# A change to a kernel

A Trainium2 kernel in raw Bass for eight cores. Each change is traced through the code before it is run; then its result is given, and at the end why.

## The inputs

From the reference program:

~~~python
kernel_name = 'mk_adaln_d1_jaxref_2048_d9c8e3'
def setup_inputs(seed: int = 0):
    np.random.seed(seed)
    _w = jnp.asarray
    def _L0_attn_setup():
        import math
        import jax, jax.numpy as jnp
        import numpy as np
        HID = 2048
        H = 16
        HKV = 8
        D = HID // H
        F = D
        SEQ = 2048
        BATCH = 2
        THETA = 10000.0
        def _rotate_half(x):
            x1, x2 = (x[..., :x.shape[-1] // 2], x[..., x.shape[-1] // 2:])
            return jnp.concatenate((-x2, x1), axis=-1)
        def _softmax_kernel(x, R):
            n = jnp.sqrt(jnp.sum(x * x, axis=-1, keepdims=True))
            x = x / jnp.maximum(n, 1e-06)
            p = jnp.einsum('...d,ed->...e', x, R)
            feats = jnp.concatenate([jnp.sin(p), jnp.cos(p)], axis=-1)
            return feats / math.sqrt(F)
        key = jax.random.key(seed)
        ks = jax.random.split(key, 10)
        s = lambda k, shape, scale=0.02: jax.random.normal(k, shape, dtype=jnp.float32) * scale
        return {'hidden_states': jax.random.normal(ks[0], (BATCH, SEQ, HID), dtype=jnp.float32), 'Wq': s(ks[1], (HID, HID)), 'bq': s(ks[2], (HID,)), 'Wk': s(ks[3], (HKV * D, HID)), 'bk': s(ks[4], (HKV * D,)), 'Wv': s(ks[5], (HKV * D, HID)), 'bv': s(ks[6], (HKV * D,)), 'Wo': s(ks[7], (HID, HID)), 'bo': s(ks[8], (HID,)), 'rand_matrix': jax.random.normal(ks[9], (F // 2, D), dtype=jnp.float32)}
    _L0_attn_in = _L0_attn_setup()
    def _L0_ffn_setup():
        import jax, jax.numpy as jnp
        import numpy as np
        DIM = 2048
        HID = 1024
        E = 8
        K = 2
        SHID = HID * 1
        INIT = 0.02
        key = jax.random.key(seed)
        ks = jax.random.split(key, 9)
        return {'x': jax.random.normal(ks[0], (2, 1024, DIM), jnp.float32), 'expert_bias': jnp.zeros((E,), jnp.float32), 'gate_w': jax.random.normal(ks[1], (E, DIM), jnp.float32) * INIT, 'w1': jax.random.normal(ks[2], (E, HID, DIM), jnp.float32) * INIT, 'w2': jax.random.normal(ks[3], (E, DIM, HID), jnp.float32) * INIT, 'w3': jax.random.normal(ks[4], (E, HID, DIM), jnp.float32) * INIT, 'sw1': jax.random.normal(ks[5], (SHID, DIM), jnp.float32) * INIT, 'sw2': jax.random.normal(ks[6], (DIM, SHID), jnp.float32) * INIT, 'sw3': jax.random.normal(ks[7], (SHID, DIM), jnp.float32) * INIT}
    _L0_ffn_in = _L0_ffn_setup()
    _L0_c = _w((lambda *s: np.random.randn(*s).astype(np.float32) * 0.05)(4, 2048))
    _L0_wmod = _w((lambda *s: np.random.randn(*s).astype(np.float32) * 0.05)(2048, 6 * 2048) * (2048 ** -0.5))
    _d = {
        "L0_attn_hidden_states": _L0_attn_in["hidden_states"],
        "L0_attn_Wq": _L0_attn_in["Wq"],
        "L0_attn_bq": _L0_attn_in["bq"],
        "L0_attn_Wk": _L0_attn_in["Wk"],
        "L0_attn_bk": _L0_attn_in["bk"],
        "L0_attn_Wv": _L0_attn_in["Wv"],
        "L0_attn_bv": _L0_attn_in["bv"],
        "L0_attn_Wo": _L0_attn_in["Wo"],
        "L0_attn_bo": _L0_attn_in["bo"],
        "L0_attn_rand_matrix": _L0_attn_in["rand_matrix"],
        "L0_ffn_expert_bias": _L0_ffn_in["expert_bias"],
        "L0_ffn_gate_w": _L0_ffn_in["gate_w"],
        "L0_ffn_w1": _L0_ffn_in["w1"],
        "L0_ffn_w2": _L0_ffn_in["w2"],
        "L0_ffn_w3": _L0_ffn_in["w3"],
        "L0_ffn_sw1": _L0_ffn_in["sw1"],
        "L0_ffn_sw2": _L0_ffn_in["sw2"],
        "L0_ffn_sw3": _L0_ffn_in["sw3"],
        "L0_c": _L0_c,
        "L0_wmod": _L0_wmod,
    }
    _x0 = _d["L0_attn_hidden_states"]
    _d["L0_attn_hidden_states"] = jax.random.normal(jax.random.fold_in(jax.random.key(seed), 1), (4, 2048, 2048), dtype=_x0.dtype)
    del _x0
    return _d
~~~

## The kernel

This version passes the check below. Parts that the changes do not touch are left out, as marked.

~~~python
import contextlib
import numpy as np
import concourse.bass as bass
import concourse.mybir as mybir
from concourse.bass_utils import run_bass_kernel_spmd
F32 = mybir.dt.float32
BF16 = mybir.dt.bfloat16
I32 = mybir.dt.int32
U32 = mybir.dt.uint32
AF = mybir.ActivationFunctionType
ALU = mybir.AluOpType
AX = mybir.AxisListType
# ... lines 13 to 16 left out
S = 2048
# ... lines 18 to 28 left out
def _prep(inputs):
# ... lines 30 to 59 left out
    shared["ebias"] = f32(inputs["L0_ffn_expert_bias"]).reshape(1, 8)
    shared["rt"] = R.T.copy()
    shared["bqc"] = np.ascontiguousarray(f32(inputs["L0_attn_bq"]).reshape(16, 128).T)
    shared["bkc"] = np.ascontiguousarray(f32(inputs["L0_attn_bk"]).reshape(8, 128).T)
    shared["bv"] = f32(inputs["L0_attn_bv"]).reshape(1, 1024)
    shared["bo"] = f32(inputs["L0_attn_bo"]).reshape(1, 2048)
    shared["ident"] = np.eye(128, dtype=np.float32)
# ... lines 67 to 73 left out
    num = np.zeros((128, 80), np.float32)
    num[:, 0:8] = 8.0 - np.arange(8)
    num[:, 8:16] = 128.0 * np.arange(8)
    num[:, 16:38] = 128.0 * np.arange(1, 23)
    num[:, 38:61] = np.arange(23)
    num[:, 61:77] = np.arange(16) % 8
    num[:, 77] = np.arange(128)
    shared["num"] = num
# ... lines 82 to 93 left out
    for core in range(8):
# ... lines 95 to 99 left out
        m["crowp"] = np.ascontiguousarray(c[b].reshape(NIC, 128).T)
# ... lines 101 to 104 left out
NB = 23
GROUPS = [(0, 12), (12, 23)]
WAVES = [(0, 4), (4, 8), (8, 12), (16, 20), (20, 23), (12, 16)]
SETS = [(0, 4), (4, 8), (8, 12), (12, 16), (16, 20), (20, 23)]
NDN = 14
NY = 8
NO = 4
SET_OPS = [0, 1, 2, 3, 4, 6, 8]
# ... lines 113 to 126 stand in the diff
NORM_STEP = {78: 0, 80: 1, 82: 2, 84: 3, 86: 4, 89: 5, 92: 6, 96: 7}
LAST = 100
def qk_unit(s):
    if 0 <= s < 32:
        return s
    if 48 <= s < 64:
        return s - 16
    return None
# ... lines 135 to 140 left out
def row_ops(i):
    return sum(4 if MODS[k] // 4 in (2, 5) else 1 for k in range(8, i))
def col_ops(i):
    return sum(3 if MODS[k] // 4 == 1 else 2 for k in range(i))
# ... lines 145 to 160 left out
def _build():
    nc = bass.Bass("TRN2", target_bir_lowering=False)
    dram = {}
    for name, shape in [
        ("xin", [TOWN, D]), ("xown", [TOWN, D]), ("crowp", [128, 16]),
        ("wqt", [4, 128, NIC, 512]), ("bqc", [128, 16]),
        ("wkt", [2, 128, NIC, 512]), ("bkc", [128, 8]),
        ("wvt", [2, 128, NIC, 512]), ("bv", [1, 1024]),
        ("wot", [4, 128, NIC, 512]), ("bo", [1, 2048]),
        ("wmod", [24, 128, NIC, 512]), ("rt", [128, 64]),
        ("wup", [8, NIC, 128, E, 256]), ("wdn", [4, 8, 128, E, 512]),
        ("tri", [128, 128]), ("num", [128, 80]), ("iota", [128, 128]),
        ("sw1i", [8, 128, NIC, 128]), ("sw3i", [8, 128, NIC, 128]),
        ("sw2i", [8, 128, D]),
        ("gwt", [128, 128]), ("ebias", [1, 8]),
        ("cost", [128, TOWN]), ("sint", [128, TOWN]),
        ("ident", [128, 128]), ("amask", [128, 128]), ("hot", [128, 7]), ("pick", [36, 4]),
    ]:
        dram[name] = nc.dram_tensor(name, shape, F32, kind="ExternalInput").ap()
# ... lines 180 to 186 left out
    with contextlib.ExitStack() as st:
        def sbuf(name, shape, dt):
            return st.enter_context(nc.sbuf_tensor(name, shape, dt))
        def sem(name):
            return st.enter_context(nc.semaphore(name))
# ... lines 192 to 197 left out
        R2 = at("R2", 128, [128, 16384], BF16)
# ... lines 199 to 204 left out
        identf = sbuf("identf", [128, 128], F32)
# ... lines 206 to 213 left out
        numb = sbuf("numb", [128, 80], F32)
# ... lines 215 to 217 left out
        invhl = sbuf("invhl", [128, 2048], BF16)
        hp = sbuf("hp", [128, 12], BF16)
        hot, pick = hp[:, 0:7], hp[0:36, 8:12]
        scolf = sbuf("scolf", [128, 16], F32)
        scol = sbuf("scol", [128, 16], BF16)
        cacol = sbuf("cacol", [128, 16], F32)
        sacol = sbuf("sacol", [128, 16], F32)
        bqc = sbuf("bqcol", [128, 16], F32)
        bkc = sbuf("bkcol", [128, 8], F32)
        bst = sbuf("bst", [128, 24], F32)
        lnc = sbuf("lnc", [128, 64], F32)
        few = sbuf("few", [128, 28], F32)
        gm, ebc, phase = few[:, 0:16], few[:, 16:24], few[:, 24:27]
        pb0 = st.enter_context(nc.psum_tensor("pb0", [128, 2048], F32))
# ... lines 232 to 243 stand in the diff
        col_v = sem("col_v")
        row_v = sem("row_v")
        mod_st = sem("mod_st")
        ln_v = sem("ln_v")
        ln_sqrt = sem("ln_sqrt")
        ln_norm = sem("ln_norm")
        ln_tr = sem("ln_tr")
        xt_a = sem("xt_a")
        xt_v = sem("xt_v")
        aff_a = sem("aff_a")
        aff_v = sem("aff_v")
        u_mm = sem("u_mm")
        u_ev = sem("u_ev")
        u_q = sem("u_q")
        n2_mm = sem("n2_mm")
# ... lines 259 to 326 left out
        rsf = RS[:]
        rsb = RS[:].bitcast(BF16)
        r34f = R34[:]
        r3b = R34[:, 0:8192].bitcast(BF16)
        r4f = R34[:, 8192:16384]
        r4b = R34[:, 8192:16384].bitcast(BF16)
        awb = AW[:]
        hT = R2[:]
# ... lines 335 to 340 stand in the diff
        vtok = r3b[:, 0:8192]
        outT = r3b
        gac = r4f[:, 0:2048]
        qc = [r4b[:, 4096 + i * 512:4096 + (i + 1) * 512] for i in range(7)]
        qs = [r4b[:, 7680 + i * 512:7680 + (i + 1) * 512] for i in range(7)]
        wturn = r4f[:, 5632:6144]
        qb = [r4b[:, 12288:12800], r4b[:, 12800:13312]]
        sq = [r4b[:, 13312:13824], r4b[:, 13824:14336]]
        turn = [r4f[:, 7168:7680], r4f[:, 7680:8192]]
        n2s = invhl[0:4, 1024:2048].bitcast(F32)
# ... lines 351 to 361 stand in the diff
        r2f = R2[:, 8192:16384].bitcast(F32)
        x1s = [rsf[:, 0:2048], rsf[:, 2048:4096], r2f[:, 0:2048], r2f[:, 2048:4096]]
        cb1 = rsf[:, 12288:14336]
        sb = rsf[:, 14336:16384]
        h2tok = invhl[:]
        h2T = rsb[:, 8192:24576]
        gsc, bi, eq, cand, o1, o2 = (modr[:, 64 * i:64 * (i + 1)] for i in range(6))
        selb = modr[:, 384:416].bitcast(BF16)
        rev8, c128, c128m, c23, tile16, lane = (
            numb[:, i:j] for i, j in
# ... lines 372 to 381 left out
        oneh, vals = trig[:], invhl[:, 0:16 * 5 * NB]
        slot3 = slots[:].rearrange("p (b c) -> p b c", c=2)
        hs = R2[:, 0:8192]
        xr = [r2f[:, 0:2048], r2f[:, 2048:4096]]
        sw2 = r3b
# ... lines 387 to 391 left out
        hb = ([R2[:, b * 1024:(b + 1) * 1024] for b in range(16)]
              + [awb[:, 14336:15360], awb[:, 15360:16384]]
              + [trig[:, 0:1024], trig[:, 1024:2048], invhl[:, 0:1024], invhl[:, 1024:2048]]
              + [modr[:].bitcast(BF16)])
        silu = [identf[:], ot[:].bitcast(F32)]
        htile = ([rowsA[:, 128 * i:128 * (i + 1)] for i in range(8)]
                 + [small[:, 128 * i:128 * (i + 1)] for i in range(4)])
        awf = AW[:].bitcast(F32)
        yt = [rsf[:, 12288 + 512 * i:12800 + 512 * i] for i in range(NY)]
        ya, yb, xq = ([awf[:, 1536 * i + 512 * j:1536 * i + 512 * (j + 1)] for i in range(NO)]
                      for j in range(3))
        gs = [awf[:, 6144:6656], awf[:, 6656:7168]]
        def slot(i):
            return awb[:, i * 2048:(i + 1) * 2048]
# ... lines 406 to 416 stand in the diff
                return kfeat.rearrange("p (g h j) -> p g h j", g=64, h=8)[
                    :, 32 * half:32 * half + 32, head, :]
# ... lines 419 to 437 stand in the diff
                    jb = MODS[i]
                    s.wait_ge(row_v, row_ops(i + 1))
                    s.dma_start(dmod[jb // 4:jb // 4 + 1, (jb % 4) * 512:(jb % 4 + 1) * 512],
                                mrow).then_inc(mod_st, 16)
                    if i == 11:
                        s.wait_ge(mod_st, 64)
                        s.wait_ge(u_mm, 1)
                        s.dma_start(gac, dmod[2:3, :].broadcast_to([128, D])).then_inc(gac_ld, 16)
                if 40 <= p < 48:
                    t = p - 40
                    s.wait_ge(u_ev, p + 1)
# ... lines 449 to 457 left out
            s.wait_ge(u_mm, 48)
            s.dma_start(iota, dram["iota"]).then_inc(iota_ld, 16)
            for t in range(4):
                if t == 0:
                    s.wait_ge(a_mm, 16)
                if t == 2:
                    s.wait_ge(u_mm, STEPS)
                s.dma_start(x1s[t], dram["xown"][t * 128:(t + 1) * 128, :]).then_inc(x1_ld[t], 16)
            s.wait_ge(mod_st, 16 * 16)
            s.wait_ge(po_mm, 32)
            s.dma_start(cb1, dmod[4:5, :].broadcast_to([128, D])).then_inc(cbs_ld, 16)
            s.dma_start(sb, dmod[3:4, :].broadcast_to([128, D])).then_inc(cbs_ld, 16)
            for t in range(8):
# ... lines 471 to 474 left out
                if t < 4:
                    s.wait_ge(xn_a, 4 * (t + 1))
                    s.wait_ge(x1_st[t], 16)
                    s.dma_start(x1s[t], dram["xown"][(t + 4) * 128:(t + 5) * 128, :]
# ... lines 479 to 481 left out
            s.dma_start(gb, dmod[5:6, :].broadcast_to([128, D])).then_inc(gb_ld, 16)
# ... lines 483 to 495 left out
            for p in range(4):
# ... lines 497 to 500 left out
                s.dma_start(gs[p % 2], dmod[5:6, p * 512:(p + 1) * 512].broadcast_to([128, 512])
                            ).then_inc(gs_ld[p % 2], 16)
                for b in range(NB):
                    n = p * NB + b
                    s.wait_ge(y_v, n + 1)
                    s.dma_start(yd[p][b * 128:(b + 1) * 128, :], yt[n % NY]).then_inc(y_st[n % NY], 16)
            for i in range(NO):
                s.wait_ge(out_st[i], 16 * (32 // NO))
        def sync_xr(s, t):
            s.wait_ge(x1_st[t % 4], 16 * (t // 4 + 1))
# ... lines 511 to 519 stand in the diff
        def load_blk(g, c):
            name, b = BLOCKS[c]
            dst, done, _ = blk_at[c]
            g.dma_start(dst.rearrange("p (c n) -> p c n", c=NIC), dram[name][b]).then_inc(done, 16)
        def load_wo(g, ob):
            g.dma_start(wo_blk[ob].rearrange("p (c n) -> p c n", c=NIC),
                        dram["wot"][ob]).then_inc(ld_wo[ob], 16)
        def pool_x1(g, w):
            t, ob = wo_tile(w)
            if ob == 0:
                g.wait_ge(x1_ld[t % 4], 16 * (t // 4 + 1))
            g.wait_ge(wo_v, w + 1)
            xsl = x1s[t % 4][:, ob * 512:(ob + 1) * 512]
            g.tensor_tensor(xsl, xsl, evt[w % 2], ALU.add).then_inc(x_add, 1)
        def pool_h2(g, t):
            if t:
                g.wait_ge(t2_mm, 2 * t)
                g.wait_ge(h2_st, 16 * t)
            else:
                g.wait_ge(iv_mm, 48)
            for k in range(4):
                cs = slice(512 * k, 512 * (k + 1))
# ... lines 542 to 547 stand in the diff
            g.dma_start(amaskb, dram["amask"]).then_inc(const_pool, 16)
            g.dma_start(trig[:, 0:1024], dram["cost"]).then_inc(const_pool, 16)
            g.dma_start(trig[:, 1024:2048], dram["sint"]).then_inc(const_pool, 16)
            g.dma_start(hot, dram["hot"]).then_inc(const_pool, 16)
            g.dma_start(pick, dram["pick"]).then_inc(const_pool, 16)
# ... lines 553 to 593 stand in the diff
            load_wo(g, 2)
            for p in range(STEPS, LAST):
                w = p - STEPS
                if w == 7:
                    g.wait_ge(f_sin, 48)
                    load_wo(g, 3)
                if w < 32:
                    pool_x1(g, w)
# ... lines 602 to 604 left out
        def load_sw(g, qi):
            par = qi % 2
            for w, (ld, up, src) in enumerate(((w1_ld, up1, "sw1i"), (w3_ld, up3, "sw3i"))):
# ... lines 608 to 610 left out
                g.dma_start(awb[:, c0:c0 + 4096].rearrange("p (c q n) -> p c q n", c=2, q=NIC),
                            dram[src][2 * qi:2 * qi + 2].rearrange("c p q n -> p c q n")
                            ).then_inc(ld[par], 16)
        def load_up(g, hc, k):
# ... lines 615 to 619 left out
            g.dma_start(ring[k][:].rearrange("p (e n) -> p e n", e=E), dram["wup"][hc, k]
                        ).then_inc(up_ld[k], 16)
        def load_dn(g, p, k):
# ... lines 623 to 625 left out
            g.dma_start(w2r[n % NDN][:].rearrange("p (e n) -> p e n", e=E), dram["wdn"][p, k]
# ... lines 627 to 646 left out
        def pool_moe(g):
# ... lines 648 to 650 left out
            g.dma_start(sw2.rearrange("p (c n) -> p c n", c=8),
                        dram["sw2i"].rearrange("c p n -> p c n")).then_inc(sw2_ld, 16)
# ... lines 653 to 688 left out
        def pe_ln(t, n):
            t.wait_ge(ln_norm, n + 1)
            for q in range(4):
                k = 4 * n + q
                if k >= 4:
                    t.wait_ge(xt_v if k % 2 else xt_a, (k - 4) // 2 + 1)
                for c in range(4):
                    ic = 4 * q + c
                    ins = t.transpose(P[2 + k % 4][:, c * 128:(c + 1) * 128],
                                      rsf[:, n * 2048 + ic * 128:n * 2048 + (ic + 1) * 128], identf[:])
                ins.then_inc(ln_tr, 1)
        def pe_mod_col(t, i):
            half, nth = mod_at(i)
            t.wait_ge(ld_s[half], 16 * nth)
            if i >= 2:
                t.wait_ge(col_v, col_ops(i - 1))
            for kc in range(NIC):
                ins = t.matmul(P[i % 2], scol[:, kc:kc + 1].broadcast_to([128, 128]),
                               slot_s[half][:, kc * 512:(kc + 1) * 512],
                               start=(kc == 0), stop=(kc == NIC - 1))
            ins.then_inc(mod_mm, 1)
        def pe_mod_row(t, i):
            half, nth = mod_at(i)
            t.wait_ge(ld_s[half], 16 * nth)
            t.wait_ge(row_v, row_ops(i))
            for kc in range(NIC):
                ins = t.matmul(P[7][0:1, :], scol[:, kc:kc + 1],
                               slot_s[half][:, kc * 512:(kc + 1) * 512],
                               start=(kc == 0), stop=(kc == NIC - 1))
            ins.then_inc(mod_mm, 1)
# ... lines 719 to 744 left out
            now = SCORES.get(p, [])
            if 1 <= pos <= len(now) - 1:
                pe_av(t, now[pos - 1])
            if pos < len(now):
                pe_score(t, now[pos])
        def pe_proj(t, p):
            c, u = divmod(p, 8)
            w, ld, nth = blk_at[c]
# ... lines 753 to 760 stand in the diff
            for ic in range(NIC):
                if is_v:
                    lhs = hT[:, ic * 1024 + u * 128:ic * 1024 + u * 128 + 128]
                    rhs = w[:, ic * 512:ic * 512 + 512]
# ... lines 765 to 770 stand in the diff
            if is_v:
                ins = t.matmul(P[p % 2], onesr[0:1], rowsA[0:1, (c - 4) * 512:(c - 3) * 512],
                               start=False, stop=True)
            ins.then_inc(u_mm, 1)
# ... lines 775 to 781 stand in the diff
                     start=(u == 0), stop=(u == 3)).then_inc(n2_mm, 1)
        def pe_inv(t, n):
            u, b = n % 4, n // 4
            t.wait_ge(b_v, 4 * b + 4)
            t.wait_ge(iv_ev, n)
            t.matmul(P[4], pick[:, u:u + 1].broadcast_to([36, 128]), inv[b % 2],
                     start=True, stop=True).then_inc(iv_mm, 1)
# ... lines 789 to 802 stand in the diff
                t.wait_ge(u_ev, STEPS)
            elif w == 2:
                t.wait_ge(row_v, row_ops(24))
            else:
                t.wait_ge(wo_v, w - 2)
            if w == 16:
                t.wait_ge(o_ev, 32)
            bank = P[(0, 1, 7)[w % 3]]
            for j in range(NIC):
                t.matmul(bank, outT[:, j * 1024 + tile * 128:j * 1024 + tile * 128 + 128],
# ... lines 813 to 818 stand in the diff
        def pe_ln2(t, n):
            t.wait_ge(h2_p, 4 * n + 4)
            if n:
                t.wait_ge(t2_ev, 2 * n)
            else:
                t.wait_ge(f_v, 3 * 48)
            for half in range(2):
                bank = P[3 + half].bitcast(BF16)
                for c in range(8):
                    ic = 8 * half + c
                    ins = t.transpose(bank[:, c * 128:(c + 1) * 128],
                                      h2tok[:, ic * 128:(ic + 1) * 128], identb[:])
                ins.then_inc(t2_mm, 1)
        def pe_gate(t, n):
# ... lines 833 to 835 left out
            for ic in range(NIC):
                ins = t.matmul(P[2][:, n * 8:(n + 1) * 8],
                               h2T[:, ic * 1024 + n * 128:ic * 1024 + n * 128 + 128],
                               gwtb[:, ic * 8:(ic + 1) * 8], start=(ic == 0), stop=(ic == NIC - 1))
            ins.then_inc(gate_mm, 1)
        def pe_up(t, ld, s, nth, pu, done):
            t.wait_ge(ld, 16 * nth)
            for ic in range(NIC):
                for th in range(2):
                    ins = t.matmul(pu[:, th * 512:(th + 1) * 512],
                                   slot(s)[:, ic * 128:(ic + 1) * 128],
                                   h2T[:, ic * 1024 + th * 512:ic * 1024 + (th + 1) * 512],
                                   start=(ic == 0), stop=(ic == NIC - 1))
            ins.then_inc(done, 1)
        def pe_hg(t, order, n):
# ... lines 851 to 853 left out
            for half in range(2):
# ... lines 855 to 858 left out
                for c in range(8):
                    ic = 8 * half + c
                    ins = t.transpose(bank[:, c * 128:(c + 1) * 128],
                                      hg[b][:, ic * 128:(ic + 1) * 128], identb[:])
                ins.then_inc(hg_mm, 1)
        def pe_set(t, n):
# ... lines 865 to 867 left out
            if n >= 2:
                m, r = divmod(n - 2, 6)
                t.wait_ge(hb_ev, m * SET_OPS[6] + SET_OPS[r + 1])
            else:
                t.wait_ge(hg_ev, 2 * NB)
            bank = P[6 + n % 2].bitcast(BF16)
            for b in range(b0, b1):
                ins = t.transpose(bank[:, (b - b0) * 128:(b - b0 + 1) * 128],
# ... lines 876 to 888 stand in the diff
            for p in range(LAST):
                if qk_unit(p - 6) is not None:
                    pe_inv(t, qk_unit(p - 6))
                if p < STEPS:
                    pe_proj(t, p)
                elif p < STEPS + 32:
                    pe_wo(t, p - STEPS)
                if qk_unit(p - 1) is not None:
                    pe_norm2(t, qk_unit(p - 1))
                if qk_unit(p - 6) is not None:
                    pe_feat(t, qk_unit(p - 6))
                if p in MOD_STEP:
                    pe_mod_row(t, MOD_STEP[p])
# ... lines 902 to 932 left out
            for q in range(32):
                tile, ob = divmod(q, 4)
                if q >= 4:
                    t.wait_ge(sd_g, q - 3)
                for hc in range(8):
                    ins = t.matmul(P[q % 4], hs[:, hc * 1024 + tile * 128:hc * 1024 + tile * 128 + 128],
                                   sw2[:, hc * 2048 + ob * 512:hc * 2048 + ob * 512 + 512],
# ... lines 940 to 950 left out
            for hc in range(8):
                off = pe_offsets(t, regs, hc, 1792)
                for g, (b0, b1) in enumerate(GROUPS):
                    for k in range(NIC):
# ... lines 955 to 958 left out
                        for b in range(b0, b1):
# ... lines 960 to 970 left out
                            elif g == 1 and b == NB - 1:
# ... lines 972 to 1025 left out
        def act_affine(s, q):
            s.wait_ge(col_v, col_ops(5 + q))
# ... lines 1028 to 1030 left out
            for ic in (4 * q, 4 * q + 1):
                s.activation(hT[:, ic * 1024:(ic + 1) * 1024], r34f[:, ic * 1024:(ic + 1) * 1024],
                             AF.Identity, bias=sacol[:, ic:ic + 1],
                             scale=cacol[:, ic:ic + 1]).then_inc(aff_a, 1)
# ... lines 1035 to 1039 left out
            s.copy(outT.rearrange("p (j h g) -> p j h g", j=16, h=16)[
                       :, :, 8 * half:8 * half + 8, 4 * i:4 * i + 4],
                   P[6].rearrange("p (g h j) -> p j h g", g=4, h=8)).then_inc(o_ev, 1)
        def act_proj(s, p):
            c, u = divmod(p, 8)
            s.wait_ge(u_mm, p + 1)
            if c in (4, 5):
                s.copy(vtok[:, u * 1024 + (c - 4) * 512:u * 1024 + (c - 3) * 512],
                       P[p % 2]).then_inc(u_ev, 1)
# ... lines 1049 to 1057 stand in the diff
            s.activation(n2s, P[2][0:4, :], AF.Sqrt).then_inc(n2_rt, 1)
        def act_inv(s, n):
            s.wait_ge(iv_mm, n + 1)
            s.wait_ge(f_v, 3 * n)
            s.copy(wturn, P[4]).then_inc(iv_ev, 1)
        def act_sin(s, n):
            s.wait_ge(f_v, 3 * n + 3)
            s.activation(feat_of(n), turn[n % 2].rearrange("p (g j) -> p g j", g=32), AF.Sin, bias=phase[:, 1:2],
# ... lines 1066 to 1072 left out
                    s.wait_ge(h2_p, 4 * n + k - 1)
                s.activation(y1[k % 2], x1s[n % 4][:, 512 * k:512 * (k + 1)], AF.Identity,
                             bias=lnc[:, c + 4:c + 5], scale=lnc[:, c + 3:c + 4]).then_inc(xn_a, 1)
        def act_t2(s, n):
            for half in range(2):
                s.wait_ge(t2_mm, 2 * n + half + 1)
                s.copy(h2T.rearrange("p (c t) -> p c t", c=NIC)[:, 8 * half:8 * half + 8,
                                                                n * 128:(n + 1) * 128],
# ... lines 1081 to 1087 stand in the diff
                act_norm(s, n)
                act_xt(s, n - 1)
            act_xt(s, 7)
            for q in range(4):
                act_affine(s, q)
            s.wait_ge(const_v, 12)
            for p in range(LAST):
                if p - 1 in SCORES:
# ... lines 1096 to 1099 left out
                if qk_unit(p - 6) is not None:
                    act_inv(s, qk_unit(p - 6))
# ... lines 1102 to 1105 left out
                n = qk_unit(p - 1)
                if n is not None and n % 4 == 3:
                    act_root(s, n // 4)
                if qk_unit(p - 7) is not None:
                    act_sin(s, qk_unit(p - 7))
# ... lines 1111 to 1166 left out
        def act_set(s, n):
# ... lines 1168 to 1175 left out
            if r < 4:
                s.copy(R2[:, b0 * 1024:b1 * 1024].rearrange("p (b c) -> p b c", b=4)[:, :, cs],
                       bank[:, 0:512].rearrange("p (b c) -> p b c", b=4)).then_inc(hb_ev, 1)
            elif r == 4:
# ... lines 1180 to 1183 left out
            else:
                s.copy(invhl[:].rearrange("p (b c) -> p b c", b=2)[:, :, cs],
# ... lines 1186 to 1202 left out
        def dve_ln(v, n):
            v.wait_ge(x_ld[n], 16)
            dve_stats(v, n, rsf[:, n * 2048:(n + 1) * 2048], 8 * n)
            dve_shift(v, n)
        def dve_xt(v, n):
            for q in (1, 3):
                k = 4 * n + q
                v.wait_ge(ln_tr, k + 1)
                v.tensor_copy(xt_dst(n, q),
                              P[2 + k % 4].rearrange("p (c t) -> p c t", c=4)).then_inc(xt_v, 1)
        def dve_col(v, i):
            jb = MODS[i]
            dst = (cacol if jb // 4 == 1 else sacol)[:, (jb % 4) * 4:(jb % 4) * 4 + 4]
            t3 = ctmp.rearrange("p (c k) -> p c k", c=4)
            first = col_ops(i)
            v.wait_ge(mod_mm, i + 1)
            v.tensor_mul(t3, P[i % 2].rearrange("p (c k) -> p c k", c=4),
                         identf[:].unsqueeze(1).broadcast_to([128, 4, 128])).then_inc(col_v, 1)
            v.wait_ge(col_v, first + 1)
            v.reduce_sum(dst, t3, axis=AX.X).then_inc(col_v, 1)
            if jb // 4 == 1:
                v.wait_ge(col_v, first + 2)
                v.tensor_scalar_add(dst, dst, 1.0).then_inc(col_v, 1)
        def dve_affine(v, q):
            v.wait_ge(col_v, col_ops(5 + q))
# ... lines 1228 to 1230 left out
            for ic in (4 * q + 2, 4 * q + 3):
                v.tensor_scalar(hT[:, ic * 1024:(ic + 1) * 1024], r34f[:, ic * 1024:(ic + 1) * 1024],
                                cacol[:, ic:ic + 1], sacol[:, ic:ic + 1],
                                ALU.mult, ALU.add).then_inc(aff_v, 1)
        def dve_row(v, i):
            kind = MODS[i] // 4
            first = row_ops(i)
            g = P[7][0:1, :]
            v.wait_ge(mod_mm, i + 1)
# ... lines 1240 to 1242 left out
            elif kind == 3:
                v.tensor_copy(mrow, g).then_inc(row_v, 1)
            else:
                v.tensor_scalar(sgn, g, 0.0, -0.5, ALU.is_ge, ALU.add).then_inc(row_v, 1)
                v.tensor_scalar(mrow, g, -1.0, 0.25, ALU.mult, ALU.max).then_inc(row_v, 1)
                v.wait_ge(row_v, first + 2)
                v.tensor_tensor(mrow, g, mrow, ALU.max).then_inc(row_v, 1)
                v.wait_ge(row_v, first + 3)
                v.scalar_tensor_tensor(mrow, mrow, 2.0, sgn, ALU.mult, ALU.mult).then_inc(row_v, 1)
        def dve_unit(v, p, n):
            ts = slice((n % 2) * 512, (n % 2) * 512 + 512)
            v.wait_ge(u_ev, p + 1)
            if n >= 7:
# ... lines 1256 to 1264 stand in the diff
            v.tensor_scalar_max(n2s, n2s, 1e-6).then_inc(b_v, 1)
            v.wait_ge(b_v, 4 * b + 1)
            v.reciprocal(n2s, n2s).then_inc(b_v, 1)
            v.wait_ge(b_v, 4 * b + 2)
            if b >= 2:
                v.wait_ge(iv_mm, 4 * (b - 1))
            v.tensor_copy(hi, n2s).then_inc(b_v, 1)
            v.wait_ge(b_v, 4 * b + 3)
            v.tensor_sub(lo, n2s, hi).then_inc(b_v, 1)
        def dve_feat(v, n):
            v.wait_ge(iv_ev, n + 1)
            v.wait_ge(p_mm, n + 1)
            v.tensor_mul(wturn, P[3], wturn).then_inc(f_v, 1)
            v.wait_ge(f_v, 3 * n + 1)
            if n >= 2:
                v.wait_ge(f_sin, n - 1)
            v.tensor_scalar(turn[n % 2], wturn, phase[:, 0:1], ROUND, ALU.add, ALU.add
                            ).then_inc(f_v, 1)
            v.wait_ge(f_v, 3 * n + 2)
            v.scalar_tensor_tensor(turn[n % 2], turn[n % 2], ROUND, wturn,
                                   ALU.subtract, ALU.subtract).then_inc(f_v, 1)
        def dve_mask(v, a):
# ... lines 1287 to 1291 left out
            v.tensor_mul(a16[a % 2].rearrange("p (g c) -> p g c", g=4),
                         P[5].rearrange("p (g c) -> p g c", g=4),
                         amaskb.unsqueeze(1).broadcast_to([128, 4, 128])).then_inc(a_v, 1)
        def dve_wo(v, w):
            tile, ob = wo_tile(w)
# ... lines 1297 to 1299 left out
            elif w == 1:
                v.wait_ge(n2_mm, 48)
            else:
                v.wait_ge(x_add, w - 1)
            v.tensor_mul(evt[w % 2], P[(0, 1, 7)[w % 3]],
                         gac[:, ob * 512:(ob + 1) * 512]).then_inc(wo_v, 1)
# ... lines 1306 to 1315 left out
        def dve_route(v):
            r3 = lambda a: a.rearrange("p (t e) -> p t e", t=8)
            r16 = lambda a: a.rearrange("p (i b) -> p i b", i=16)
            lane23 = lambda a: a.unsqueeze(2).broadcast_to([128, 16, NB])
            best, rev = gm[:, 0:8], gm[:, 8:16]
            last = lambda a, n: a.unsqueeze(2).broadcast_to([128, 8, n])
            v.wait_ge(gate_sg, 1)
            v.tensor_tensor(r3(bi), r3(gsc), ebc.unsqueeze(1).broadcast_to([128, 8, 8]),
                            ALU.add).then_inc(rt_v, 1)
            for c, o in enumerate((o1, o2)):
# ... lines 1326 to 1331 left out
                v.tensor_tensor(r3(cand), r3(eq), rev8.unsqueeze(1).broadcast_to([128, 8, 8]),
# ... lines 1333 to 1355 left out
            v.tensor_tensor(r3(cmpA), last(car[:, 64:72], 8),
                            c128.unsqueeze(1).broadcast_to([128, 8, 8]), ALU.is_gt).then_inc(rt_v, 1)
# ... lines 1358 to 1364 left out
            v.scalar_tensor_tensor(r3(basep), start[:, 0:8].unsqueeze(1).broadcast_to([128, 8, 8]),
# ... lines 1366 to 1375 left out
            v.tensor_tensor(cmpB.rearrange("p (i m) -> p i m", i=16),
                            pAB.unsqueeze(2).broadcast_to([128, 16, 22]),
                            c128m.unsqueeze(1).broadcast_to([128, 16, 22]), ALU.is_ge).then_inc(rt_v, 1)
# ... lines 1379 to 1383 left out
            v.tensor_tensor(r16(inblk), c23.unsqueeze(1).broadcast_to([128, 16, NB]),
# ... lines 1385 to 1390 left out
            v.tensor_tensor(oneh.rearrange("p (i s) -> p i s", i=16),
                            iota.unsqueeze(1).broadcast_to([128, 16, 128]),
                            within.unsqueeze(2).broadcast_to([128, 16, 128]), ALU.is_equal
# ... lines 1394 to 1406 left out
            v.tensor_tensor(e3, c23[0:1].unsqueeze(2).broadcast_to([1, NB, 8]),
                            start[0:1, 1:9].unsqueeze(1).broadcast_to([1, NB, 8]),
# ... lines 1409 to 1415 left out
            v.wait_ge(rt_mm, 2)
            v.wait_ge(rt_v, 58)
            v.tensor_copy(tabS, P[6][:, 128:128 + 5 * NB]).then_inc(slot_v, 1)
            v.wait_ge(slot_v, 1)
            part = lambda q: tabS[:, q * NB:(q + 1) * NB]
            v.scalar_tensor_tensor(slot3[:, :, 0], part(1), 128.0, part(0), ALU.mult, ALU.add
                                   ).then_inc(slot_v, 1)
            v.tensor_add(part(2), part(2), part(3)).then_inc(tab_v, 1)
# ... lines 1424 to 1430 stand in the diff
                v.tensor_scalar_mul(rs[0:64, c:c + 64], rtf[1][0:64], INV2PI).then_inc(const_v, 1)
                v.tensor_scalar_mul(rs[64:128, c:c + 64], rtf[1][64:128], -INV2PI
                                    ).then_inc(const_v, 1)
            v.memset(onesr, 1.0).then_inc(const_v, 1)
            v.memset(invhl[:], 0.0).then_inc(const_v, 1)
            v.memset(phase[0:64, 0:2], 0.0).then_inc(const_v, 1)
# ... lines 1437 to 1453 stand in the diff
            v.wait_ge(const_pool, 16 * 9)
            v.wait_ge(const_v, 12)
            for p in range(LAST):
                if p - 1 in SCORES and len(SCORES[p - 1]) > 2:
                    dve_mask(v, SCORES[p - 1][2])
                for a in SCORES.get(p, [])[:2]:
# ... lines 1460 to 1470 stand in the diff
                    dve_wo(v, p - STEPS)
                if p in NORM_STEP:
                    dve_ln2(v, NORM_STEP[p])
            dve_route(v)
            for hc in range(8):
                v.wait_ge(mo_s, hc + 1)
                v.wait_ge(up3, hc + 1)
                v.tensor_mul(hs[:, hc * 1024:(hc + 1) * 1024], scr,
                             pb1[:, (hc % 2) * 1024:(hc % 2) * 1024 + 1024]).then_inc(mo_h, 1)
            v.wait_ge(gb_ld, 16)
            for q in range(32):
                tile, ob = divmod(q, 4)
                if ob == 0:
                    v.wait_ge(xr_ld[tile % 2], 16 * (tile // 2 + 1))
                v.wait_ge(sd_mm, q + 1)
                v.tensor_mul(sdt[q % 2], P[q % 4], gb[:, ob * 512:(ob + 1) * 512]).then_inc(sd_g, 1)
                v.wait_ge(sd_g, q + 1)
                xsl = xr[tile % 2][:, ob * 512:(ob + 1) * 512]
# ... lines 1489 to 1525 left out
def kernel(**inputs):
    in_maps = _prep(inputs)
    nc = _build()
    res = run_bass_kernel_spmd(nc, in_maps, core_ids=list(range(8)))
# ... lines 1530 to 1535 left out
~~~

## The check

Each version is built for the chip and then run in the instruction-level simulator with its race detector on. The run must end, and the outputs must be finite and agree with the reference within bounds. A version can fail by a data race, a semaphore race, a deadlock, NaN or inf, wrong values, a read of memory that it has not written, or a refusal by the build. The simulator fills memory that was never written with NaN and refuses most reads of bytes that still belong to an earlier tile.

## Change 1, to the kernel above

~~~diff
--- before.py
+++ after.py
@@ -113,14 +113,8 @@
 BLOCKS = [("wkt", 0), ("wkt", 1), ("wqt", 0), ("wqt", 1),
           ("wvt", 0), ("wvt", 1), ("wqt", 2), ("wqt", 3)]
 STEPS = 64
-MODS = [4, 5, 6, 7, 0, 1, 2, 3] + list(range(8, 24))
-MOD_STEP = {}
-for _i in range(8):
-    MOD_STEP[8 * (_i // 2) + (2, 5)[_i % 2]] = 8 + _i
-for _i in range(6):
-    MOD_STEP[32 + 8 * (_i // 3) + (1, 4, 6)[_i % 3]] = 16 + _i
-MOD_STEP[50] = 22
-MOD_STEP[53] = 23
+MODS = [4, 5, 6, 7, 0, 1, 2, 3, 8, 9, 10, 11, 20, 21, 22, 23] + list(range(12, 20))
+MOD_STEP = {1 + 3 * _i: 8 + _i for _i in range(16)}
 SCORES = {}
 for _a in range(32):
     SCORES.setdefault((56 if _a < 16 else 71) + (_a % 16) // 3, []).append(_a)
@@ -232,12 +226,15 @@
         pb1 = st.enter_context(nc.psum_tensor("pb1", [128, 2048], F32))
         P = [(pb0 if i < 4 else pb1)[:, (i % 4) * 512:(i % 4) * 512 + 512] for i in range(8)]
         const_sp = sem("const_sp")
+        scol_ld = sem("scol_ld")
+        ident_ld = sem("ident_ld")
+        sq_a = sem("sq_a")
         const_pool = sem("const_pool")
         const_v = sem("const_v")
         scol_done = sem("scol_done")
         ld_s = [sem("ld_s0"), sem("ld_s1")]
-        ld_q = {2: sem("ld_q2"), 3: sem("ld_q3"), 5: sem("ld_q5")}
-        ld_wo = [ld_s[0], ld_s[1], sem("ld_wo2"), sem("ld_wo3")]
+        ld_q = {2: sem("ld_q2"), 3: sem("ld_q3"), 5: sem("ld_q5"), 6: sem("ld_q6")}
+        ld_wo = [ld_s[1], ld_s[0], sem("ld_wo2"), sem("ld_wo3")]
         bo_ld = sem("bo_ld")
         x_ld = [sem("x_ld%d" % i) for i in range(8)]
         mod_mm = sem("mod_mm")
@@ -335,6 +332,7 @@
         ctmp = R2[:, 15360:16384].bitcast(F32)
         slot_s = [awb[:, 0:8192], awb[:, 8192:16384]]
         slot_q = {i: rsb[:, j * 8192:(j + 1) * 8192] for i, j in ((2, 0), (3, 1), (5, 3))}
+        slot_q[6] = r3b[:, 8192:16384]
         qfeat = rsb[:, 0:16384]
         kfeat = rsb[:, 16384:24576]
         v16 = rsb[:, 24576:32768]
@@ -351,11 +349,11 @@
         inv = [invhl[0:36, 0:512], invhl[0:36, 512:1024]]
         a16 = [modr[:, 0:256].bitcast(BF16), modr[:, 256:512].bitcast(BF16)]
         mrow = modr[0:1, :]
-        sgn = r3b[0:1, 8192:8704]
+        sgn = r3b[0:1, 0:512]
         rtf = [modr[:, 0:64], modr[:, 64:128]]
         cosT = trig[:, 0:1024]
         sinT = trig[:, 1024:2048]
-        wo_blk = [slot_s[0], slot_s[1], R2[:, 0:8192], r4b[:, 4096:12288]]
+        wo_blk = [slot_s[1], slot_s[0], R2[:, 0:8192], r4b[:, 4096:12288]]
         bo_row = trig[0:1, :]
         evt = [r4f[:, 6144:6656], r4f[:, 6656:7168]]
         y1 = turn
@@ -406,11 +404,9 @@
         blk_at = [(slot_q[2], ld_q[2], 1), (slot_q[3], ld_q[3], 1),
                   (slot_q[2], ld_q[2], 2), (slot_q[3], ld_q[3], 2),
                   (slot_q[5], ld_q[5], 1), (slot_q[3], ld_q[3], 3),
-                  (slot_s[0], ld_s[0], 12), (slot_s[1], ld_s[1], 14)]
+                  (slot_q[6], ld_q[6], 1), (slot_s[0], ld_s[0], 13)]
         def mod_at(i):
-            if i < 22:
-                return i % 2, i // 2 + 1
-            return 1, i - 10
+            return i % 2, i // 2 + 1
         def feat_of(n):
             head, half = (n if n < 16 else n - 16) // 2, n % 2
             if n < 16:
@@ -419,19 +415,19 @@
             return qfeat[:, head * 1024 + half * 512:head * 1024 + half * 512 + 512].rearrange(
                 "p (g j) -> p g j", g=32)
         def sync_prog(s):
-            s.dma_start(scolf[:], dram["crowp"]).then_inc(const_sp, 16)
+            s.dma_start(scolf[:], dram["crowp"]).then_inc(scol_ld, 16)
             for t in range(8):
                 s.dma_start(rsf[:, t * 2048:(t + 1) * 2048],
                             dram["xin"][t * 128:(t + 1) * 128, :]).then_inc(x_ld[t], 16)
                 if t == 0:
-                    s.dma_start(identf[:], dram["ident"]).then_inc(const_sp, 16)
-                    s.dma_start(rtf[0], dram["rt"]).then_inc(const_sp, 16)
-                    s.dma_start(rtf[1][0:64], dram["rt"][64:128, :]).then_inc(const_sp, 16)
-                    s.dma_start(rtf[1][64:128], dram["rt"][0:64, :]).then_inc(const_sp, 16)
-                    s.dma_start(numb[:], dram["num"]).then_inc(const_sp, 16)
-                    s.dma_start(bqc[:], dram["bqc"]).then_inc(const_sp, 16)
-                    s.dma_start(bkc[:], dram["bkc"]).then_inc(const_sp, 16)
-                    s.dma_start(ebc, dram["ebias"].broadcast_to([128, 8])).then_inc(const_sp, 16)
+                    s.dma_start(identf[:], dram["ident"]).then_inc(ident_ld, 16)
+            s.dma_start(rtf[0], dram["rt"]).then_inc(const_sp, 16)
+            s.dma_start(rtf[1][0:64], dram["rt"][64:128, :]).then_inc(const_sp, 16)
+            s.dma_start(rtf[1][64:128], dram["rt"][0:64, :]).then_inc(const_sp, 16)
+            s.dma_start(numb[:], dram["num"]).then_inc(const_sp, 16)
+            s.dma_start(bqc[:], dram["bqc"]).then_inc(const_sp, 16)
+            s.dma_start(bkc[:], dram["bkc"]).then_inc(const_sp, 16)
+            s.dma_start(ebc, dram["ebias"].broadcast_to([128, 8])).then_inc(const_sp, 16)
             for p in range(STEPS):
                 if p in MOD_STEP:
                     i = MOD_STEP[p]
@@ -511,9 +507,7 @@
             s.dma_start(xr[t % 2], x1d[t * 128:(t + 1) * 128, :]).then_inc(xr_ld[t % 2], 16)
         def load_mod(g, i):
             half, _ = mod_at(i)
-            if i >= 22:
-                g.wait_ge(mod_mm, i)
-            elif i >= 2:
+            if i >= 2:
                 g.wait_ge(mod_mm, i - 1)
             g.dma_start(slot_s[half].rearrange("p (c n) -> p c n", c=NIC),
                         dram["wmod"][MODS[i]]).then_inc(ld_s[half], 16)
@@ -542,6 +536,7 @@
                 g.wait_ge(y1_v, 4 * t + k + 1)
                 g.tensor_tensor(h2tok[:, cs], y1[k % 2], sb[:, cs], ALU.add).then_inc(h2_p, 1)
         def gpsimd_prog(g):
+            g.wait_ge(x_ld[1], 16)
             load_mod(g, 0)
             load_mod(g, 1)
             g.dma_start(identb[:], dram["ident"]).then_inc(const_pool, 16)
@@ -553,41 +548,40 @@
             g.dma_start(gwtb, dram["gwt"]).then_inc(const_pool, 16)
             g.dma_start(trib, dram["tri"]).then_inc(const_pool, 16)
             g.dma_start(rowsA[0:1, :], dram["bv"]).then_inc(const_pool, 16)
-            for i in range(2, 7):
+            for i in range(2, 8):
                 load_mod(g, i)
             g.wait_ge(ln_tr, 8)
             load_blk(g, 0)
-            for i in (7, 8, 9):
-                load_mod(g, i)
+            load_mod(g, 8)
             g.wait_ge(ln_tr, 16)
             load_blk(g, 1)
-            for i in (10, 11):
+            for i in (9, 10, 11):
                 load_mod(g, i)
             g.wait_ge(u_mm, 8)
             load_blk(g, 2)
-            for i in (12, 13):
+            load_mod(g, 12)
+            g.wait_ge(aff_a, 8)
+            g.wait_ge(aff_v, 8)
+            load_blk(g, 6)
+            for i in (13, 14):
                 load_mod(g, i)
             g.wait_ge(u_mm, 16)
             load_blk(g, 3)
-            for i in (14, 15):
+            for i in (15, 16):
                 load_mod(g, i)
             g.wait_ge(ln_tr, 32)
             load_blk(g, 4)
-            for i in (16, 17, 18):
+            for i in (17, 18, 19):
                 load_mod(g, i)
             g.wait_ge(u_mm, 32)
             load_blk(g, 5)
-            for i in (19, 20, 21):
+            for i in (20, 21, 22, 23):
                 load_mod(g, i)
-            g.wait_ge(mod_mm, 21)
-            load_blk(g, 6)
-            for i in (22, 23):
-                load_mod(g, i)
+            g.wait_ge(mod_mm, 23)
+            load_blk(g, 7)
             g.wait_ge(mod_mm, 24)
-            load_blk(g, 7)
-            g.wait_ge(u_mm, 56)
             load_wo(g, 0)
-            g.wait_ge(u_q, 3 * 48)
+            g.wait_ge(u_q, 2 * 48)
             g.dma_start(bo_row, dram["bo"]).then_inc(bo_ld, 16)
             g.wait_ge(u_mm, STEPS)
             load_wo(g, 1)
@@ -753,8 +747,7 @@
             if u == 0:
                 t.wait_ge(ld, 16 * nth)
             if p == 0:
-                t.wait_ge(aff_a, 8)
-                t.wait_ge(aff_v, 8)
+                t.wait_ge(col_v, col_ops(7))
             if p >= 2:
                 t.wait_ge(u_ev, p - 1)
             is_v = c in (4, 5)
@@ -765,6 +758,9 @@
                 else:
                     lhs = w[:, ic * 512 + (u // 2) * 128:ic * 512 + (u // 2) * 128 + 128]
                     rhs = hT[:, ic * 1024 + (u % 2) * 512:ic * 1024 + (u % 2) * 512 + 512]
+                if p == 0 and ic % 4 == 0:
+                    t.wait_ge(aff_a, ic // 2 + 2)
+                    t.wait_ge(aff_v, ic // 2 + 2)
                 ins = t.matmul(P[p % 2], lhs, rhs, start=(ic == 0), stop=(not is_v and ic == NIC - 1))
                 if ic in (4, 9):
                     pe_pending(t, p, ic // 5)
@@ -775,7 +771,7 @@
             pe_pending(t, p, 2)
         def pe_norm2(t, n):
             u, b = n % 4, n // 4
-            t.wait_ge(u_q, 3 * n + 3)
+            t.wait_ge(sq_a, n + 1)
             if u == 0 and b:
                 t.wait_ge(n2_rt, b)
             t.matmul(P[2][0:4, :], hot[:, 3 - u:7 - u], sq[n % 2],
@@ -789,14 +785,14 @@
         def pe_feat(t, n):
             if n:
                 t.wait_ge(f_v, 3 * n - 2)
+            t.wait_ge(u_q, 2 * n + 2)
             t.matmul(P[3], rc, qc[n % 7], start=True, stop=False)
             t.matmul(P[3], rs, qs[n % 7], start=False, stop=True).then_inc(p_mm, 1)
         def pe_wo(t, w):
             tile, ob = wo_tile(w)
             if w < 16 and tile == 0:
-                t.wait_ge(ld_wo[ob], 16 * (13, 15, 1, 1)[ob])
+                t.wait_ge(ld_wo[ob], 16 * (13, 14, 1, 1)[ob])
             if w == 0:
-                t.wait_ge(bo_ld, 16)
                 t.wait_ge(o_ev, 16)
                 t.wait_ge(u_ev, STEPS - 1)
             elif w == 1:
@@ -813,6 +809,8 @@
                          wo_blk[ob][:, j * 512:(j + 1) * 512], start=(j == 0), stop=False)
                 if j in (4, 9):
                     pe_pending(t, STEPS + w, j // 5)
+            if w == 0:
+                t.wait_ge(bo_ld, 16)
             t.matmul(bank, onesr[0:1], bo_row[:, ob * 512:(ob + 1) * 512],
                      start=False, stop=True).then_inc(wo_mm, 1)
             pe_pending(t, STEPS + w, 2)
@@ -876,13 +874,14 @@
                                   htile[b % 12], identb[:])
             ins.then_inc(t_mm, 1)
         def tensor_prog(t):
-            t.wait_ge(const_sp, 16 * 9)
+            t.wait_ge(ident_ld, 16)
             t.wait_ge(scol_done, 1)
-            for i in range(4):
-                pe_ln(t, 2 * i)
-                pe_ln(t, 2 * i + 1)
-                pe_mod_col(t, i)
-            for i in range(4, 8):
+            for i in range(5):
+                pe_ln(t, i)
+            pe_mod_col(t, 0)
+            for i in range(5, 8):
+                pe_ln(t, i)
+            for i in range(1, 8):
                 pe_mod_col(t, i)
             t.wait_ge(const_pool, 16 * 9)
             t.wait_ge(const_v, 12)
@@ -1049,9 +1048,13 @@
                 return
             n = qk_unit(p)
             if n >= 2:
-                s.wait_ge(u_q, 3 * n - 3)
+                s.wait_ge(u_q, 2 * n - 2)
             col = bkc[:, n // 2:n // 2 + 1] if n < 16 else bqc[:, n // 2 - 8:n // 2 - 7]
             s.activation(qb[n % 2], P[p % 2], AF.Identity, bias=col).then_inc(u_ev, 1)
+            s.wait_ge(u_ev, p + 1)
+            if n >= 2:
+                s.wait_ge(n2_mm, n - 1)
+            s.activation(sq[n % 2], qb[n % 2], AF.Square).then_inc(sq_a, 1)
         def act_root(s, b):
             s.wait_ge(n2_mm, 4 * b + 4)
             s.wait_ge(b_v, 4 * b)
@@ -1081,7 +1084,7 @@
                        P[3 + half].bitcast(BF16).rearrange("p (c t) -> p c t", c=8)
                        ).then_inc(t2_ev, 1)
         def scalar_prog(s):
-            s.wait_ge(const_sp, 16 * 9)
+            s.wait_ge(scol_ld, 16)
             s.activation(scol[:], scolf[:], AF.Silu).then_inc(scol_done, 1)
             act_norm(s, 0)
             for n in range(1, 8):
@@ -1256,9 +1259,6 @@
                 v.wait_ge(p_mm, n - 6)
             v.tensor_mul(qc[n % 7], qb[n % 2], cosT[:, ts]).then_inc(u_q, 1)
             v.tensor_mul(qs[n % 7], qb[n % 2], sinT[:, ts]).then_inc(u_q, 1)
-            if n >= 2:
-                v.wait_ge(n2_mm, n - 1)
-            v.tensor_mul(sq[n % 2], qb[n % 2], qb[n % 2]).then_inc(u_q, 1)
         def dve_inverse(v, b):
             hi, lo = inv[b % 2][0:4], inv[b % 2][32:36]
             v.wait_ge(n2_rt, b + 1)
@@ -1424,7 +1424,15 @@
             v.wait_ge(tab_v, 1)
             v.tensor_add(slot3[:, :, 1].bitcast(F32), part(2), part(4)).then_inc(slot_v, 1)
         def vector_prog(v):
-            v.wait_ge(const_sp, 16 * 9)
+            dve_ln(v, 0)
+            for i in range(1, 8):
+                if i == 6:
+                    v.wait_ge(ident_ld, 16)
+                    dve_col(v, 0)
+                dve_ln(v, i)
+                dve_xt(v, i - 1)
+            dve_xt(v, 7)
+            v.wait_ge(const_sp, 16 * 7)
             v.tensor_scalar_mul(rc[:, 0:64], rtf[0], INV2PI).then_inc(const_v, 1)
             v.tensor_scalar_mul(rc[:, 64:128], rtf[0], INV2PI).then_inc(const_v, 1)
             for c in (0, 64):
@@ -1437,17 +1445,8 @@
             v.memset(phase[64:128, 0:1], 0.25).then_inc(const_v, 1)
             v.memset(phase[64:128, 1:2], 1.5707963).then_inc(const_v, 1)
             v.memset(phase[:, 2:3], -TURN).then_inc(const_v, 1)
-            dve_ln(v, 0)
-            dve_ln(v, 1)
-            dve_xt(v, 0)
-            for i in range(3):
-                dve_ln(v, 2 * i + 2)
-                dve_xt(v, 2 * i + 1)
+            for i in range(1, 4):
                 dve_col(v, i)
-                dve_ln(v, 2 * i + 3)
-                dve_xt(v, 2 * i + 2)
-            dve_xt(v, 7)
-            dve_col(v, 3)
             for i in range(4, 8):
                 dve_col(v, i)
                 dve_affine(v, i - 4)
@@ -1460,11 +1459,11 @@
                     dve_mask(v, a)
                 if p < STEPS and qk_unit(p) is not None:
                     dve_unit(v, p, qk_unit(p))
+                if qk_unit(p - 6) is not None:
+                    dve_feat(v, qk_unit(p - 6))
                 n = qk_unit(p - 1)
                 if n is not None and n % 4 == 3:
                     dve_inverse(v, n // 4)
-                if qk_unit(p - 6) is not None:
-                    dve_feat(v, qk_unit(p - 6))
                 if p in MOD_STEP:
                     dve_row(v, MOD_STEP[p])
                 if STEPS <= p < STEPS + 32:
~~~

### Trace

1. The hunks, in diff order.
- `MODS` and `MOD_STEP`: row mods 8..23 now fall at steps 1, 4, ..., 46, and the kind 2 and 5 blocks come first.
- Semaphores: `scol_ld`, `ident_ld`, `sq_a` and `ld_q[6]` are new, and the two halves of `ld_wo` are swapped.
- Buffers: `slot_q[6]` is `r3b[:, 8192:16384]`, `sgn` moves to `r3b[0:1, 0:512]`, `wo_blk` 0 and 1 swap. `blk_at` sends block 6 to `slot_q[6]` and block 7 to `slot_s[0]` with count 13.
- `mod_at` and `load_mod` become plain alternation.
- Sync queue: the constants other than crowp and ident go after the eight x loads.
- Pool: new load order, and the bo gate becomes `2 * 48`.
- PE: affine waits are spread over p=0, `sq_a` replaces `u_q` in norm2, feat gains a `u_q` wait, `bo_ld` is waited for later, LN and mod order changes.
- ACT: Square moves here from DVE.
- DVE: LN precedes the constants, and feat precedes inverse.

2. Load counts. Mods 0..23 alternate, so each of `ld_s[0]` and `ld_s[1]` gets 12. Block 7 is the 13th on `ld_s[0]`, matching `(slot_s[0], ld_s[0], 13)`. `load_wo(g, 0)` goes to `ld_s[1]` as its 13th, and `load_wo(g, 1)` to `ld_s[0]` as its 14th. `(13, 14, 1, 1)` agrees.

3. Are the slots free when overwritten? Mod i waits `mod_mm >= i - 1`, so mod i-2 has been consumed. Block 7 waits for 23 (mod 22, half 0), wo 0 waits for 24 (mod 23, half 1), and wo 1 waits `u_mm` 64, after block 7's step 63. Each overwrite follows its last reader.

4. Can the Pool order deadlock against PE?
- Mods 2..7 need `mod_mm` 1..6, all from column matmuls. Block 0 follows, before PE's step 0.
- Mod 10 needs mod 8 (step 1), and mod 11 needs mod 9 (step 4). `u_mm` 8 needs only block 0 and mods up to 9 before step 7's projection.
- Mod 12 needs step 7's mod 10, and 13 needs step 10. `u_mm` 16 needs block 1 and mod 12 (step 13), both loaded. Block 3 precedes step 24.
- Mod 18 needs mod 16 (step 25), 19 needs step 28, `u_mm` 32 then opens block 5 before step 40. Mods 20..23 need steps 31, 34, 37, 40. Mod 22 runs at step 43 and mod 23 at step 46.
Every awaited event lies behind loads already issued, so no cycle appears.

5. `slot_q[6]`. These bytes are `r34f` columns 4096..8191, the LN transposes ic 4..7. Pool waits `aff_a` 8 and `aff_v` 8, the totals, so all affine reads are done. `vtok` uses only `r3b[:, 0:8192]`. `outT` covers the whole of `r3b`, but scores start at step 56, and ACT's copy of an AV result follows that PE work. Block 6 is read at steps 48..55, and the Trainium skill's TensorE page says matmuls complete in program order. The region is free when `outT` arrives.

6. `sgn` in `r3b[0:1, 0:512]`. It lies in ic 0. The first use is i=8, behind `mod_mm` 9, hence behind PE step 0, which waits for all affine work at ic 12. The last use is i=15, step 22. PE at step 25 waits `row_ops(16)`, before any V matmul at step 32 whose result writes `vtok`. Both sides are ordered.

7. Row order. `gac` needs dmod row 2, jb 8..11, which are i=8..11, and `mod_st` 64 covers exactly those four stores. The total of 16 stores still meets `16 * 16`. The lines of `dve_row` that guard `mrow` against its store are left out; the number of stores has not changed.

8. Constants. `const_sp` now gets rt three times, num, bqc, bkc and ebias: seven, matching `16 * 7`. ACT's first use of bkc follows `const_v` 12, and DVE issues those after its `const_sp` wait. The `const_v` count is 2+4+1+1+4 = 12. PE waits `ident_ld`, and DVE waits it before `dve_col(v, 0)`. The rearranged reads are covered.

9. Startup cycle? PE runs LN 0..4, then column mod 0. LN n needs DVE `dve_xt(n-1)`: LN 4 needs xt 3, done in DVE's i=4 trip, with `dve_ln(4)` there too. DVE's i=6 trip waits `mod_mm` 1, which needs nothing past xt 3 and mod 0's load. LN 5 then needs xt 4, done in trip 5, before that wait. LN 7 needs xt 6, and trip 7 does `dve_ln(7)` before it. Column mod 2 needs `col_ops(1)` = 3, and mod 3 needs `dve_col(1)`, after the constants. It runs through.

10. PE p=0. Thresholds at ic 0, 4, 8, 12 are 2, 4, 6, 8, and each q gives two increments per engine covering ic 4q..4q+3. Does starting early hit P[0]? Its last reader is `dve_col` 6, covered by `col_ops(7)`. P[1] at p=1 follows `aff_v` 8, issued after `dve_col` 7. `ctmp` overlaps ic 15 only, whose affine follows every column op.

11. ACT Square. ACT waits its own `u_ev` p+1 before reading `qb`. `sq[n % 2]` waits `n2_mm` n-1, meaning norm2 of n-2 is done. The `qb` rewrite waits `u_q` 2n-2, and ACT's own older Square is covered by ACT's wait for `u_mm` p+1: PE's norm2 of n-2 waited `sq_a` n-1 before proj(p). PE norm2(n) waits `sq_a` n+1. At PE step p-1 norm2 of the unit at p-2 comes before proj(p), so ACT's wait is satisfiable.

12. Does `evt` collide with ACT's new read? `evt[0]` is `r4f[:, 6144:6656]`, exactly `qb[0]` and `qb[1]`, and DVE writes it at p=64. Square for n=47 reads `qb[1]` on ACT; none of `pe_wo` 0's waits covers it and `pe_wo` 0 precedes norm2(47), so `wo_mm` 1 alone would not order them. But DVE at p=64 first runs `dve_feat` for unit 58, n=42, with `p_mm` 43; PE issues that feature after norm2(47), which waited `sq_a` 48. `dve_inverse` at n=47 also needs `n2_rt` 12, after `n2_mm` 48. For `evt[1]` (the `sq` pair), `v.wait_ge(n2_mm, 48)` serves at w=1.

13. Other `u_q` users. `pe_feat` now waits 2n+2 for `qc` and `qs`; bo waits 96, so every `cosT` and `sinT` read is done. `bo_ld` is taken before w=0's bias matmul; Pool's path to it needs no output-projection result.

14. Feat before inverse. At p=4b+4 feat handles n=4b-2, whose inverse ran at p=4b. `f_sin` n-1 comes from ACT's previous trip, which holds no root. No new cycle.

15. Left-out code may still name the swapped `awb` halves or old counts; nothing printed does. The riskiest new access is Square's read of `qb[1]` against `evt[0]`, closed by `v.wait_ge(p_mm, n + 1)` in `dve_feat`. The printed lines show no fault, so a pass is the forecast.

Verdict before the run: it passes the check (chance of passing: 86 in 100).

### Result

The version passed the check. It also gave the right result on a Trainium2 chip.

## Why change 1 passed

A near version failed with a data race:

~~~text
RaceCondition: Serialization hazard (Vector (DVE) instruction with SBUF inputs in different quadrants then Vector (DVE) read through the second SBUF read interface): the earlier instruction is DVE instruction #128 and engine DVE is only synchronized with DVE instructions through #127 when the current instruction issues; the earlier instruction's two SBUF tensor inputs start in different quadrants (groups of 32 partitions), the current one has two SBUF tensor inputs or may run in a two-port perf mode (trn2: and reads a quadrant of the earlier one's second input), and the engine does not wait until it is empty before any instruction after the earlier one, the current one included: it can hang. [cut]
~~~

From that version to this one:

~~~diff
--- before.py
+++ after.py
@@ -114,5 +114,5 @@
           ("wvt", 0), ("wvt", 1), ("wqt", 2), ("wqt", 3)]
 STEPS = 64
-MODS = [4, 5, 6, 7, 0, 1, 2, 3] + list(range(8, 24))
+MODS = [4, 5, 6, 7, 0, 1, 2, 3, 8, 9, 10, 11, 20, 21, 22, 23] + list(range(12, 20))
 MOD_STEP = {1 + 3 * _i: 8 + _i for _i in range(16)}
 SCORES = {}
@@ -350,5 +350,5 @@
         a16 = [modr[:, 0:256].bitcast(BF16), modr[:, 256:512].bitcast(BF16)]
         mrow = modr[0:1, :]
-        sgn = invhl[64:65, 0:512]
+        sgn = r3b[0:1, 0:512]
         rtf = [modr[:, 0:64], modr[:, 64:128]]
         cosT = trig[:, 0:1024]
~~~

The weakest spot is the scratch row `sgn`. Its old place, `r3b[0:1, 8192:8704]`, now lies in `slot_q[6]`, so it had to move. For kinds 2 and 5 `dve_row` ends with `scalar_tensor_tensor(mrow, mrow, 2.0, sgn, ...)`, which has two SBUF tensor inputs, and `mrow` starts at partition 0.

In the near version `sgn = invhl[64:65, 0:512]` starts in quadrant 2. The VectorE page and the message give the same trn2 rule: after such an instruction, a later one that reads the second input's quadrant through the second SBUF interface, with no wait on the first, no drain and no held instruction up to and including the later one, can hang. Of the two lines that differ, only `sgn` moves an operand to other partitions, while `MODS` only reorders the row blocks, so the earlier instruction is this one. The later is likely a `dve_unit` multiply such as `qb[n % 2]` by `cosT`, which spans all partitions. The message names neither line.

`sgn = r3b[0:1, 0:512]` puts both inputs in quadrant 0, as the old kernel did. The new `MODS` makes that place free: kinds 2 and 5 are i=8..15, at steps 1 to 22, before `vtok` is written from step 32. Under `list(range(8, 24))` kind 5 would be i=20..23, at steps 37 to 46, on top of live `vtok` (not run).

The trace in hindsight. The forecast was right. Step 6 decided half of the case: it showed `sgn` free between the affine reads and the first `vtok` write, through `row_ops(16)` at step 25. It did not ask in which quadrants `mrow` and `sgn` start, the risk that the near version hit. Step 15 put the riskiest access at Square's read against `evt[0]`; the near run points to `sgn` instead.

Load counts, column ranges, step numbers and semaphore values recount as written. Step 7 left the `mrow` store guard, and step 15 the unprinted users of the `awb` halves, to left-out lines; the pass settles both doubts for the checker, and the chip run gave the right result.

To carry over. When scratch for a VectorE instruction with two SBUF tensor inputs is moved, check that both inputs still start in the same quadrant of 32 partitions, as well as that the new bytes are free over every use.
